# A change to a kernel

A Trainium2 kernel in raw Bass. Each change is traced through the code before it is run; then its result is given, and at the end why.

## The inputs

The reference program's inputs, by name, type and shape:

~~~text
x: float32 [2, 1024, 256]
ctx_1024: float32 [2, 77, 256]
L0_xattn_w_q: float32 [256, 256]
L0_xattn_w_k: float32 [256, 256]
L0_xattn_w_v: float32 [256, 256]
L0_xattn_w_o: float32 [256, 256]
L0_ffn_gate_w: float32 [8, 256]
L0_ffn_w1: float32 [8, 256, 256]
L0_ffn_w2: float32 [8, 256, 256]
L0_ffn_w3: float32 [8, 256, 256]
L0_ffn_sw1: float32 [256, 256]
L0_ffn_sw2: float32 [256, 256]
L0_ffn_sw3: float32 [256, 256]
L0_ffn_expert_bias: float32 [8]
~~~

## The kernel

This version passes the check below. Parts that the changes do not touch are left out, as marked.

~~~python
import numpy as np
import concourse.bass as bass
from concourse import mybir
F32 = mybir.dt.float32
F32R = mybir.dt.float32r
BF16 = mybir.dt.bfloat16
I32 = mybir.dt.int32
U32 = mybir.dt.uint32
ALU = mybir.AluOpType
ACT = mybir.ActivationFunctionType
AXX = mybir.AxisListType.X
P = 128
BATCH, SEQ, DIM = 2, 1024, 256
KEYS, HEADS = 77, 16
HD = DIM // HEADS
TOKENS = BATCH * SEQ
TILES = TOKENS // P
TILES_PER_BATCH = SEQ // P
KT = DIM // P
EXPERTS, TOPK = 8, 2
EPS = 1e-5
BANK = 512
HEADS_PER_BANK = 4
BANK_COLS = HEADS_PER_BANK * KEYS
HALF_COLS = HEADS * KEYS // 2
CHUNKS = -(-HEADS * KEYS // P)
PCOLS = CHUNKS * P
VHEADS = 3
VN = CHUNKS * VHEADS
HV = HD + 1
UP = 2 * DIM
EW = KT * UP + KT * DIM
PAD_TILES = 3
REGION = TOKENS + PAD_TILES * P
ROW = DIM + 3
ID_EVEN, SCORE, ID_ODD = DIM, DIM + 1, DIM + 2
RESULTS = TOPK * TOKENS
TILES_B = TOPK * TOKENS // P + EXPERTS - 1
SPLIT_STEPS = 12
SPLIT = EXPERTS * EW // SPLIT_STEPS
SUM_BUFS = 4
LIST_BUFS = 4
FIRST, LAST = -2, TILES + 1
ROUTE_LINKS, ROUTE_SCORES = 10, 8
LAST_ROUTE_MASK = 8
TABLE_TILES = 13
def head_base(c):
    return min(P * c // KEYS, HEADS - VHEADS)
def need(eng, semaphore, value):
    if not isinstance(value, int) or value > 0:
        eng.wait_ge(semaphore, value)
def live(known, shift):
    return known is None or 0 <= known + shift < TILES
def splitting(known):
    return known is None or 2 <= known < 2 + SPLIT_STEPS
def run_phase_a(eng, step):
    for i in range(FIRST, 4):
        step(i, i % 2, i, 0)
    for batch, (lo, hi) in enumerate(((4, TILES_PER_BATCH), (TILES_PER_BATCH, TILES - 2))):
        with eng.Fori(lo // 2, hi // 2) as turn:
            for par in range(2):
                step(turn * 2 + par, par, None, batch)
    for i in range(TILES - 2, LAST):
        step(i, i % 2, i, 1)
# ... lines 65 to 68 left out
        for buf in range(LIST_BUFS):
# ... lines 70 to 72 left out
def cols(n, width=DIM):
    return bass.ds(n * width, width)
def v3(t, a):
    return t.rearrange("p (a b) -> p a b", a=a)
def layer_kernel(nc, x, ctxt, wqt, wkt, wvt, wot, gatet, bias, wffn, out):
    def sb(name, n, dt=F32):
        return nc.alloc_sbuf_tensor(name, [P, n], dt)
    lists = nc.dram_tensor("lists", [EXPERTS * REGION + P, ROW], F32, kind="Internal").ap()
    value_rows = nc.dram_tensor("value_rows", [BATCH, HEADS * KEYS, HD], F32, kind="Internal").ap()
    results = nc.dram_tensor("results", [RESULTS + 2 * P, DIM], F32, kind="Internal").ap()
    resid = sb("resid", TILES * DIM)
    wq, wk, wv, wo = (sb(n, KT * DIM) for n in ("wq", "wk", "wv", "wo"))
# ... lines 85 to 87 left out
    bias_b = sb("bias_b", EXPERTS)
# ... lines 89 to 103 left out
    minus_half, silu_table = sb("minus_half", 1), sb("silu_table", 1)
    iota_e = sb("iota_e", EXPERTS)
# ... lines 106 to 109 left out
    ids = sb("ids", TILES * TOPK, I32)
    stats1, mv1, ve1, rstd1 = sb("stats1", 6), sb("mv1", 2), sb("ve1", 1), sb("rstd1", 1)
    stats2, mv2, ve2, rstd2 = sb("stats2", 6), sb("mv2", 2), sb("ve2", 1), sb("rstd2", 1)
# ... lines 113 to 118 left out
    attn, attn_t = sb("attn", DIM), sb("attn_t", DIM)
    xn2 = sb("xn2", 2 * (DIM + 1))
    x2_hi, x2_lo = sb("x2_hi", 2 * DIM, F32R), sb("x2_lo", 2 * DIM, F32R)
    act_s, silu_s, hid = sb("act_s", DIM), sb("silu_s", DIM), sb("hid", 2 * DIM)
    h_hi, h_lo = sb("h_hi", DIM, F32R), sb("h_lo", DIM, F32R)
    th8, score, ranked, top8 = (sb(n, EXPERTS) for n in ("th8", "score", "ranked", "top8"))
    top8_i = sb("top8_i", EXPERTS, U32)
    chosen_f = sb("chosen_f", TOPK)
    picked = sb("picked", TOPK * EXPERTS)
    mask_bf, mask_sum = sb("mask_bf", EXPERTS, BF16), sb("mask_sum", EXPERTS, BF16)
    onehot, picked_r = sb("onehot", 2 * TOPK * EXPERTS), sb("picked_r", TOPK * EXPERTS)
    scores2, ranks2 = sb("scores2", TILES * TOPK), sb("ranks2", TOPK)
    dest_f, dest = sb("dest_f", TOPK), sb("dest", 2 * TOPK, I32)
    row_space = sb("row_space", LIST_BUFS * ROW)
    scaled = list_rows = row_space
    v_raw = row_space[0:KEYS, 0:BATCH * DIM]
    v_rows = row_space[:, BATCH * DIM:BATCH * DIM + BATCH * CHUNKS * HD]
    counts, counts_i = sb("counts", EXPERTS), sb("counts_i", EXPERTS, I32)
# ... lines 137 to 143 left out
    psum = nc.alloc_psum_tensor("psum", [P, 8 * BANK], F32)
    bank = [psum[:, n * BANK:(n + 1) * BANK] for n in range(8)]
    o_b, q_b, t_b, h_b = bank[4:8]
# ... lines 147 to 149 left out
    s = {name: nc.alloc_semaphore(name) for name in (
# ... lines 151 to 159 left out
    split_in, scat = [s["split_in0"], s["split_in1"]], [s["scat0"], s["scat1"]]
    b_in, b_out = [s[f"b_in{n}"] for n in range(LIST_BUFS)], [s["b_out0"], s["b_out1"]]
    c_in = [s[f"c_in{n}"] for n in range(SUM_BUFS)]
    with nc.Block() as block:
# ... lines 164 to 221 left out
        def _(pool):
# ... lines 223 to 257 left out
            pool.iota(ids[:, :], pattern=[[P * TOPK, TILES], [1, TOPK]], base=0,
                      channel_multiplier=TOPK).then_inc(s["pads_done"], 1)
            def scatter(par):
                for k in range(TOPK):
                    n = par * TOPK + k
                    pool.indirect_dma_start(
                        lists, bass.IndirectOffsetOnAxis(ap=dest[:, n:n + 1], axis=0),
                        scaled[:, cols(n, ROW)], None).then_inc(scat[par], 16)
            def step(i, par, known, _):
                if live(known, -1):
                    pool.wait_ge(s["ln2_step"], 3 * i)
                    pool.tensor_tensor(rstd2[:, :], ve2[:, :], minus_half[:, :], ALU.pow).then_inc(s["pow2"], 1)
                if live(known, -3):
                    pool.wait_ge(s["scaled_done"], 3 * TOPK * (i - 2))
                    pool.wait_ge(s["dest_step"], 3 * (i - 2))
                if live(known, 2):
                    pool.wait_ge(s["ln1_step"], 3 * (i + 3))
                    pool.tensor_tensor(rstd1[:, :], ve1[:, :], minus_half[:, :], ALU.pow).then_inc(s["pow1"], 1)
                if live(known, -3):
                    if known == TILES + 1:
                        pool.wait_ge(s["pad_out"], 16 * (EXPERTS + 1))
                    scatter(1 - par)
                if known == -1:
                    pool.wait_ge(s["shared_hi"], 1)
                    pool.tensor_tensor(w_lo[:, cols(EXPERTS, EW)], w_stage[:, 0:EW],
                                       w_hi[:, cols(EXPERTS, EW)].bitcast(F32),
                                       ALU.subtract).then_inc(s["shared_lo"], 1)
                if splitting(known):
                    pool.wait_ge(s["split_hi"], i - 1)
                    pool.tensor_tensor(w_lo[:, cols(i - 2, SPLIT)], w_stage[:, cols(par, SPLIT)],
                                       w_hi[:, cols(i - 2, SPLIT)].bitcast(F32),
                                       ALU.subtract).then_inc(s["split_lo"], 1)
                if live(known, -2):
                    if known == 2:
                        pool.wait_ge(s["pads_done"], 6)
                    links = ROUTE_LINKS if known == TILES + 1 else ROUTE_SCORES
                    pool.wait_ge(s["route_step"], (i - 2) * ROUTE_LINKS + links)
                    need(pool, scat[par], (i - 2 - par) * 8 * TOPK)
                    for k in range(TOPK):
                        n = par * TOPK + k
                        a = n * ROW
                        score_k = scores2[:, cols((i - 2) * TOPK + k, 1)]
                        xs = xn2[:, cols(par, DIM + 1)]
                        pool.tensor_tensor(scaled[:, a:a + DIM], xs[:, 0:DIM],
                                           score_k.to_broadcast([P, DIM]), ALU.mult).then_inc(s["scaled_done"], 1)
                        pool.tensor_tensor(scaled[:, a + SCORE:a + SCORE + 1], xs[:, DIM:DIM + 1],
                                           score_k, ALU.mult).then_inc(s["scaled_done"], 1)
                        id_k = ids[:, cols((i - 2) * TOPK + k, 1)]
                        pool.tensor_copy(scaled[:, a + ID_EVEN:a + ID_ODD + 1:2].bitcast(I32),
                                         id_k.to_broadcast([P, 2])).then_inc(s["scaled_done"], 1)
            run_phase_a(pool, step)
            for i in (TILES + 1, TILES + 2):
                step(i, i % 2, i, 1)
            for j in range(TILES_B):
                par = j % 2
                pool.wait_ge(s["b_y"], j + 1)
                index = meta[:, 2 * j + par:2 * j + par + 1].bitcast(I32)
                pool.indirect_dma_start(
                    results, bass.IndirectOffsetOnAxis(ap=index, axis=0),
                    y_rows[:, cols(par)], None).then_inc(b_out[par], 16)
        @block.scalar
        def _(act):
# ... lines 320 to 338 left out
            def step(i, par, known, _):
                if live(known, -1):
                    act.wait_ge(s["ot_ps"], i)
                    act.activation(attn_t[:, :], q_b[:, 0:DIM], ACT.Copy).then_inc(s["ot_out"], 1)
                if live(known, 1):
                    act.wait_ge(s["t1_ps"], i + 2)
                    act.activation(xn_t[:, :], q_b[:, 0:DIM], ACT.Copy).then_inc(s["t1_out"], 1)
                if live(known, -2):
                    act.wait_ge(s["t2_ps"], i - 1)
                    act.activation(x2_hi[:, 0:DIM], t_b[:, 0:DIM], ACT.Copy).then_inc(s["x2_high"], 1)
                if live(known, 1):
                    act.wait_ge(s["q_ps"], i + 2)
                    act.activation(q_hi[:, :], q_b[:, 0:DIM], ACT.Copy).then_inc(s["q_high"], 1)
                if live(known, 0):
                    exponentials(i, 0)
                if live(known, -2):
                    act.wait_ge(s["h_ps"], i - 1)
                    need(act, s["silu_done"], i - 2)
                    act.activation(act_s[:, :], h_b[:, 0:DIM], ACT.Tanh, scale=0.5).then_inc(s["tanh_h"], 1)
                if live(known, 0):
                    exponentials(i, 1)
                if live(known, -2):
                    act.wait_ge(s["gate_ps"], i - 1)
                    act.activation(th8[:, :], t_b[:, 0:EXPERTS], ACT.Tanh, scale=0.5).then_inc(s["tanh_g"], 1)
                if live(known, 0):
                    for g in range(3):
                        act.wait_ge(s["pt_ps"], 3 * i + g + 1)
                        n = min(BANK, PCOLS - BANK * g)
                        act.activation(probs_t[:, BANK * g:BANK * g + n], bank[g][:, 0:n],
                                       ACT.Copy).then_inc(s["pt_out"], 1)
                if live(known, -2):
                    act.wait_ge(s["ht_ps"], i - 1)
                    act.activation(h_hi[:, :], t_b[:, 0:DIM], ACT.Copy).then_inc(s["h_high"], 1)
                if splitting(known):
                    act.wait_ge(split_in[par], (i - par) * 8)
                    act.activation(w_hi[:, cols(i - 2, SPLIT)], w_stage[:, cols(par, SPLIT)],
                                   ACT.Copy).then_inc(s["split_hi"], 1)
                if known == -1:
                    act.wait_ge(s["shared_in"], 16)
                    act.activation(w_hi[:, cols(EXPERTS, EW)], w_stage[:, 0:EW], ACT.Copy).then_inc(s["shared_hi"], 1)
            run_phase_a(act, step)
            act.wait_ge(s["t2_ps"], TILES)
            act.activation(x2_hi[:, 0:DIM], t_b[:, 0:DIM], ACT.Copy).then_inc(s["x2_high"], 1)
            act.wait_ge(s["gate_ps"], TILES)
            act.activation(th8[:, :], t_b[:, 0:EXPERTS], ACT.Tanh, scale=0.5).then_inc(s["tanh_g"], 1)
            act.wait_ge(s["h_ps"], TILES)
            act.wait_ge(s["silu_done"], TILES - 1)
            act.activation(act_s[:, :], h_b[:, 0:DIM], ACT.Tanh, scale=0.5).then_inc(s["tanh_h"], 1)
            act.wait_ge(s["ht_ps"], TILES)
            act.activation(h_hi[:, :], t_b[:, 0:DIM], ACT.Copy).then_inc(s["h_high"], 1)
            act.activation(silu_table[:, :], minus_half[:, :], ACT.Silu).then_inc(s["table_in"], 1)
            def x_high(j, par):
                act.wait_ge(s["b_t_ps"], j + 1)
                act.activation(x2_hi[:, cols(par)], q_b[:, 0:DIM], ACT.Copy).then_inc(s["b_x_high"], 1)
            def silu(j, par):
                act.wait_ge(s["b_h_ps"], j + 1)
                need(act, s["b_hid"], j)
                act.activation(act_s[:, :], hidden_b[par][:, 0:DIM], ACT.Silu).then_inc(s["b_silu"], 1)
            def step_b(j, buf, known):
                par = buf % 2
                act.wait_ge(s["b_ht_ps"], j + 1)
# ... lines 400 to 420 left out
        def _(dve):
            tt, stt, ts = dve.tensor_tensor, dve.scalar_tensor_tensor, dve.tensor_scalar
            def chain(semaphore, before):
                count = [0]
                def link(ins, until=True):
                    count[0] += 1
                    ins.then_inc(semaphore, 1)
                    if until:
                        dve.wait_ge(semaphore, before + count[0])
                return link
            def values(b):
                dve.wait_ge(s[f"v_in{b}"], 32)
                view = v3(vals[:, cols(b, VN * HV)], VN)
                rows = v3(v_rows[:, cols(b, CHUNKS * HD)], CHUNKS)
                for h in range(VHEADS):
                    tt(view[:, h::VHEADS, 0:HD], rows, val_mask[:, h::VHEADS].unsqueeze(2)
                       .to_broadcast([P, CHUNKS, HD]), ALU.mult).then_inc(s["v_done"], 1)
                dve.tensor_copy(view[:, :, HD:HV], val_mask[:, :].unsqueeze(2)).then_inc(s["v_done"], 1)
            def keys(b):
                for half in range(2):
                    for raw, part in ((k_raw_hi, k_hi), (k_raw_lo, k_lo)):
                        tt(v3(part[:, cols(b * 2 + half, BANK_COLS)], HEADS_PER_BANK),
                           raw[:, cols(half * BATCH + b, KEYS)].bitcast(F32).unsqueeze(1)
                           .to_broadcast([P, HEADS_PER_BANK, KEYS]),
                           head_mask[:, :].unsqueeze(2).to_broadcast([P, HEADS_PER_BANK, KEYS]),
                           ALU.mult).then_inc(s["k_masked"], 1)
            def less_max(g):
                tt(probs[:, cols(g, HALF_COLS)].rearrange("p (b h k) -> p b h k", b=2, k=KEYS),
                   score_view[:, 2 * g:2 * g + 2, :, :],
                   v3(row_max[:, cols(g, HEADS // 2)], 2).unsqueeze(3)
                   .to_broadcast([P, 2, HEADS_PER_BANK, KEYS]), ALU.subtract).then_inc(s["subbed"], 1)
            def step(i, par, known, _):
                if live(known, -3):
                    place = chain(s["dest_step"], (i - 3) * 3)
                    ranks = ranks2[:, :]
                    dve.wait_ge(s["rank_ps"], i - 2)
                    if known == TILES:
                        dve.tensor_copy(counts_i[:, :], t_b[:, EXPERTS:2 * EXPERTS]).then_inc(s["early_counts"], 1)
                    tt(v3(picked_r[:, :], TOPK), v3(onehot[:, cols(1 - par, TOPK * EXPERTS)], TOPK),
                       t_b[:, 0:EXPERTS].unsqueeze(1).to_broadcast([P, TOPK, EXPERTS]),
                       ALU.mult).then_inc(s["rank_read"], 1)
                if live(known, 0):
                    dve.wait_ge(s["s_ps"], i + 1)
                    dve.tensor_reduce(v3(row_max[:, :], 4), score_view, axis=AXX, op=ALU.max).then_inc(s["maxed"], 1)
                if live(known, -3):
                    dve.wait_ge(s["rank_read"], i - 2)
                    place(dve.tensor_reduce(ranks, v3(picked_r[:, :], TOPK), axis=AXX, op=ALU.add), until=False)
                if live(known, -2):
# ... lines 469 to 575 left out
                if known == FIRST:
# ... lines 577 to 581 left out
                    dve.wait_ge(s["gate_high"], 1)
                    tt(gate_lo[:, :], gate_raw[:, :], gate_hi[:, :].bitcast(F32), ALU.subtract).then_inc(s["gate_low"], 1)
                    dve.wait_ge(s["bias_in"], 16)
                    dve.wait_ge(s["filled"], 14)
                if known == 0:
                    keys(1)
                    values(1)
            run_phase_a(dve, step)
            last = TILES - 1
            def ranks_read(t, source):
                dve.wait_ge(s["rank_ps"], t + 1)
                tt(v3(picked_r[:, :], TOPK), v3(onehot[:, cols(t % 2, TOPK * EXPERTS)], TOPK),
                   source[:, 0:EXPERTS].unsqueeze(1).to_broadcast([P, TOPK, EXPERTS]),
                   ALU.mult).then_inc(s["rank_read"], 1)
                dve.wait_ge(s["rank_read"], t + 1)
            ranks_read(last - 1, t_b)
            place = chain(s["dest_step"], (last - 1) * 3)
            place(dve.tensor_reduce(ranks2[:, :], v3(picked_r[:, :], TOPK), axis=AXX, op=ALU.add))
            place(stt(dest_f[:, :], chosen_f[:, :], float(REGION), ranks2[:, :], ALU.mult, ALU.add), until=False)
            dve.wait_ge(s["x2_high"], TILES)
            tt(x2_lo[:, 0:DIM], t_b[:, 0:DIM], x2_hi[:, 0:DIM].bitcast(F32), ALU.subtract).then_inc(s["x2_low"], 1)
            dve.wait_ge(s["dest_step"], (last - 1) * 3 + 2)
            dve.wait_ge(s["scaled_done"], 3 * TOPK * last)
            place(dve.tensor_copy(dest[:, cols(1 - last % 2, TOPK)], dest_f[:, :]), until=False)
            link = chain(s["route_step"], last * ROUTE_LINKS)
            hot = onehot[:, cols(last % 2, TOPK * EXPERTS)]
            dve.wait_ge(s["tanh_g"], TILES)
            link(ts(score[:, :], th8[:, :], 0.5, 0.5, ALU.mult, ALU.add))
            link(tt(ranked[:, :], score[:, :], bias_b[:, :], ALU.add))
            link(dve.max(top8[:, :], ranked[:, :]))
            link(dve.max_index(top8_i[:, :], top8[:, :], ranked[:, :]))
            link(dve.tensor_copy(chosen_f[:, :], top8_i[:, 0:TOPK]))
            link(tt(v3(hot, TOPK), iota_e[:, :].unsqueeze(1).to_broadcast([P, TOPK, EXPERTS]),
                    chosen_f[:, :].unsqueeze(2).to_broadcast([P, TOPK, EXPERTS]), ALU.is_equal), until=False)
            link(tt(mask_sum[:, :], mask_sum[:, :], mask_bf[:, :], ALU.add))
            link(tt(mask_bf[:, :], hot[:, 0:EXPERTS], hot[:, EXPERTS:], ALU.add), until=False)
            link(tt(v3(picked[:, :], TOPK), v3(hot, TOPK),
                    score[:, :].unsqueeze(1).to_broadcast([P, TOPK, EXPERTS]), ALU.mult))
            link(dve.tensor_reduce(scores2[:, cols(last, TOPK)], v3(picked[:, :], TOPK), axis=AXX, op=ALU.add),
                 until=False)
            ranks_read(last, bank[1])
            place = chain(s["dest_step"], last * 3)
            place(dve.tensor_reduce(ranks2[:, :], v3(picked_r[:, :], TOPK), axis=AXX, op=ALU.add))
            place(stt(dest_f[:, :], chosen_f[:, :], float(REGION), ranks2[:, :], ALU.mult, ALU.add))
            dve.wait_ge(s["scaled_done"], 3 * TOPK * TILES)
            place(dve.tensor_copy(dest[:, cols(last % 2, TOPK)], dest_f[:, :]), until=False)
            dve.wait_ge(s["tanh_h"], TILES)
            stt(silu_s[:, :], act_s[:, :], 1.0, h_b[:, 0:DIM], ALU.add, ALU.mult).then_inc(s["silu_done"], 1)
            dve.wait_ge(s["silu_done"], TILES)
            stt(hid[:, 0:DIM], silu_s[:, :], 0.5, h_b[:, DIM:2 * DIM], ALU.mult, ALU.mult).then_inc(s["hid_done"], 1)
            link = chain(s["table_step"], 0)
            link(dve.tensor_copy(counts[:, :], bank[1][:, EXPERTS:2 * EXPERTS]))
            link(tt(v3(over[:, :], EXPERTS), counts[:, :].unsqueeze(2).to_broadcast([P, EXPERTS, TILES]),
                    iota_m[:, :].unsqueeze(1).to_broadcast([P, EXPERTS, TILES]), ALU.is_gt))
            link(dve.tensor_reduce(n_tiles[:, :], v3(over[:, :], EXPERTS), axis=AXX, op=ALU.add))
            dve.wait_ge(s["h_high"], TILES)
            tt(h_lo[:, :], t_b[:, 0:DIM], h_hi[:, :].bitcast(F32), ALU.subtract).then_inc(s["h_low"], 1)
            link(dve.tensor_tensor_scan(end_tile[:, :], ones_e[:, :], n_tiles[:, :], 0.0, ALU.mult, ALU.add))
            link(tt(v3(passed[:, :], TILES_B), iota_j[:, :].unsqueeze(2).to_broadcast([P, TILES_B, EXPERTS]),
                    end_tile[:, :].unsqueeze(1).to_broadcast([P, TILES_B, EXPERTS]), ALU.is_ge))
# ... lines 642 to 647 left out
            link(stt(row_f[:, :], row_f[:, :], float(P), before_f[:, :], ALU.mult, ALU.add))
            link(ts(row_i[:, :], row_f[:, :], float(EXPERTS * REGION), None, ALU.min), until=False)
            link(ts(column_i[:, :], expert_f[:, :], float(EXPERTS - 1), float(EW), ALU.min, ALU.mult), until=False)
            dve.wait_ge(s["y_ps"], TILES)
            x2 = resid[:, cols(last)]
            tt(x2, x2, h_b[:, 0:DIM], ALU.add).then_inc(s["acc_done"], 1)
            def x_low(j, par):
                dve.wait_ge(s["b_x_high"], j + 1)
                tt(x2_lo[:, cols(par)], q_b[:, 0:DIM], x2_hi[:, cols(par)].bitcast(F32),
                   ALU.subtract).then_inc(s["b_x_low"], 1)
            def keep_meta(j, buf):
                dve.wait_ge(s["b_t_ps"], j + 1)
                a = buf * ROW + (ID_EVEN, SCORE)[buf % 2]
                dve.tensor_copy(meta[:, cols(j, 2)].bitcast(I32),
                                list_rows[:, a:a + 2].bitcast(I32)).then_inc(s["b_meta"], 1)
            def hidden(j, par):
                dve.wait_ge(s["b_silu"], j + 1)
# ... lines 665 to 690 left out
        def _(pe):
            mm = pe.matmul
            def product(to, stationary, moving, start=True, stop=True):
                (ah, al), (bh, bl) = stationary, moving
                mm(to, ah, bl, start=start, stop=False)
                mm(to, al, bh, start=False, stop=False)
                return mm(to, ah, bh, start=False, stop=stop)
            def transposed(to, rows):
                for kt in range(KT):
                    last = pe.transpose(to[:, cols(kt, P)], rows[:, cols(kt, P)], ident[:, :])
                return last
# ... lines 702 to 709 left out
            def values():
                pe.wait_ge(s["wv_in"], 16)
                for b in range(BATCH):
                    for kt in range(KT):
                        last = mm(bank[0][0:KEYS, cols(b)], ctx_t[:, cols(kt * BATCH + b, KEYS)],
                                  wv[:, cols(kt)], start=kt == 0, stop=kt == KT - 1)
                last.then_inc(s["v_ps"], 1)
            def scores(half, batch):
                for r in range(2):
                    rows = slice(64 * r, 64 * r + 64)
                    q = [t[rows, cols(half, P)] for t in (q_hi, q_lo)]
                    k = [t[rows, cols(batch * 2 + half, BANK_COLS)] for t in (k_hi, k_lo)]
                    last = product(bank[2 * half + r][:, 0:BANK_COLS], q, k)
                return last
            def shared_gate_up():
                for kt in range(KT):
                    w = EXPERTS * EW + kt * UP
                    last = product(h_b, [t[:, cols(kt, P)] for t in (x2_hi, x2_lo)],
                                   [t[:, w:w + UP] for t in (w_hi, w_lo)],
                                   start=kt == 0, stop=kt == KT - 1)
                return last
            def shared_down():
                for kt in range(KT):
                    w = EXPERTS * EW + KT * UP + kt * DIM
                    last = product(h_b[:, 0:DIM], [t[:, cols(kt, P)] for t in (h_hi, h_lo)],
                                   [t[:, w:w + DIM] for t in (w_hi, w_lo)],
                                   start=kt == 0, stop=kt == KT - 1)
                return last
            def router():
                for kt in range(KT):
                    last = product(t_b[:, 0:EXPERTS], [t[:, cols(kt, P)] for t in (x2_hi, x2_lo)],
                                   [t[:, cols(kt, EXPERTS)] for t in (gate_hi, gate_lo)],
                                   start=kt == 0, stop=kt == KT - 1)
                return last
            def ranks(to):
                mm(to, upper[:, :], mask_bf[:, :], start=True, stop=False)
                return mm(to, ones[:, :], mask_sum[:, :], start=False, stop=True)
            def counts(to):
                mm(to[:, EXPERTS:2 * EXPERTS], ones[:, :], mask_sum[:, :], start=True, stop=False)
                mm(to[:, EXPERTS:2 * EXPERTS], ones[:, :], mask_bf[:, :], start=False, stop=True)
            def step(i, par, known, batch):
# ... lines 751 to 759 left out
                if live(known, -1):
                    pe.wait_ge(s["normed"], i)
                    transposed(q_b, attn).then_inc(s["ot_ps"], 1)
                if live(known, -3):
                    pe.wait_ge(s["route_step"], (i - 2) * ROUTE_LINKS)
                    if known == TILES:
                        counts(t_b)
                    ranks(t_b[:, 0:EXPERTS]).then_inc(s["rank_ps"], 1)
                if live(known, 0):
                    scores(1, batch).then_inc(s["s_ps"], 1)
                if live(known, 1):
# ... lines 771 to 773 left out
                    need(pe, s["ot_out"], i)
                    transposed(q_b, xn).then_inc(s["t1_ps"], 1)
                if live(known, -2):
                    pe.wait_ge(s["xn2_done"], i - 1)
                    need(pe, s["rank_read"], i - 2)
                    transposed(t_b, xn2[:, cols(par, DIM + 1)]).then_inc(s["t2_ps"], 1)
                if live(known, -1):
                    if known == 1:
                        pe.wait_ge(s["wo_in"], 16)
                    pe.wait_ge(s["ot_out"], i)
                    for kt in range(KT):
                        last = mm(o_b[:, 0:DIM], attn_t[:, cols(kt, P)], wo[:, cols(kt)],
                                  start=kt == 0, stop=kt == KT - 1)
                    last.then_inc(s["o_ps"], 1)
                if live(known, 1):
                    if known == -1:
                        pe.wait_ge(s["wq_in"], 16)
# ... lines 791 to 796 left out
                if live(known, -2):
                    if known == 2:
                        pe.wait_ge(s["shared_lo"], 1)
                        pe.wait_ge(s["gate_low"], 1)
                    pe.wait_ge(s["x2_low"], i - 1)
                    need(pe, s["acc_done"], i - 2)
                    shared_gate_up().then_inc(s["h_ps"], 1)
                    router().then_inc(s["gate_ps"], 1)
                if live(known, 0):
                    if known == 0:
                        pe.wait_ge(s["filled"], 14)
# ... lines 808 to 829 left out
                    last.then_inc(s["pv_ps"], 1)
                if live(known, -2):
                    pe.wait_ge(s["h_low"], i - 1)
                    shared_down().then_inc(s["y_ps"], 1)
            values()
            run_phase_a(pe, step)
            last_tile = TILES - 1
            pe.wait_ge(s["route_step"], last_tile * ROUTE_LINKS)
            ranks(t_b[:, 0:EXPERTS]).then_inc(s["rank_ps"], 1)
            pe.wait_ge(s["xn2_done"], TILES)
            pe.wait_ge(s["rank_read"], last_tile)
            transposed(t_b, xn2[:, cols(last_tile % 2, DIM + 1)]).then_inc(s["t2_ps"], 1)
            pe.wait_ge(s["x2_low"], TILES)
            router().then_inc(s["gate_ps"], 1)
            pe.wait_ge(s["acc_done"], last_tile)
            shared_gate_up().then_inc(s["h_ps"], 1)
            pe.wait_ge(s["route_step"], last_tile * ROUTE_LINKS + LAST_ROUTE_MASK)
            counts(bank[1])
            ranks(bank[1][:, 0:EXPERTS]).then_inc(s["rank_ps"], 1)
            pe.wait_ge(s["hid_done"], TILES)
            pe.wait_ge(s["tanh_g"], TILES)
            transposed(t_b, hid).then_inc(s["ht_ps"], 1)
            pe.wait_ge(s["h_low"], TILES)
            shared_down().then_inc(s["y_ps"], 1)
            pe.wait_ge(s["split_lo"], SPLIT_STEPS)
            pe.wait_ge(s["table_step"], TABLE_TILES)
            def rows_transposed(j):
                need(pe, s["b_x_low"], j)
                pe.wait_ge(b_in[j % LIST_BUFS], 16 * (j // LIST_BUFS + 1))
                transposed(q_b, list_rows[:, cols(j % LIST_BUFS, ROW)]).then_inc(s["b_t_ps"], 1)
            def first_column(j):
                return pe.value_load(column_i[0:1, j:j + 1], min_val=0, max_val=(EXPERTS - 1) * EW)
# ... lines 862 to 891 left out
_OUT = ((BATCH, SEQ, DIM), "float32")
def _partition_first(w_t):
    n = w_t.shape[-1]
    return np.ascontiguousarray(w_t.reshape(KT, P, n).transpose(1, 0, 2).reshape(P, KT * n))
def kernel(**inputs):
# ... lines 897 to 901 left out
    def expert(w1, w3, w2):
        up = _partition_first(np.concatenate([w1.T, w3.T], axis=1))
        return np.concatenate([up, _partition_first(w2.T)], axis=1)
# ... lines 905 to 918 left out
    args = [nc.dram_tensor(n, v.shape, mybir.dt.from_np(v.dtype), kind="ExternalInput").ap()
            for n, v in arrays.items()]
    out = nc.dram_tensor("out_x", (TOKENS, DIM), mybir.dt.from_np(np.dtype(_OUT[1])), kind="ExternalOutput").ap()
# ... lines 922 to 925 left out
~~~

## The check

Each version is built for the chip and then run in the instruction-level simulator with its race detector on. The run must end, and the outputs must be finite and agree with the reference within bounds. A version can fail by a data race, a semaphore race, a deadlock, NaN or inf, wrong values, a read of memory that it has not written, or a refusal by the build. The simulator fills memory that was never written with NaN and refuses most reads of bytes that still belong to an earlier tile.

## Change 1, to the kernel above

~~~diff
--- before.py
+++ after.py
@@ -40,7 +40,8 @@
 SPLIT = EXPERTS * EW // SPLIT_STEPS
 SUM_BUFS = 4
 LIST_BUFS = 4
-FIRST, LAST = -2, TILES + 1
+FIRST, LAST = -2, TILES
+TILE_A, TILE_B = TILES - 2, TILES - 1
 ROUTE_LINKS, ROUTE_SCORES = 10, 8
 LAST_ROUTE_MASK = 8
 TABLE_TILES = 13
@@ -263,6 +264,21 @@
                     pool.indirect_dma_start(
                         lists, bass.IndirectOffsetOnAxis(ap=dest[:, n:n + 1], axis=0),
                         scaled[:, cols(n, ROW)], None).then_inc(scat[par], 16)
+            def scale_rows(t, par, links):
+                pool.wait_ge(s["route_step"], t * ROUTE_LINKS + links)
+                need(pool, scat[par], (t - par) * 8 * TOPK)
+                for k in range(TOPK):
+                    n = par * TOPK + k
+                    a = n * ROW
+                    score_k = scores2[:, cols(t * TOPK + k, 1)]
+                    xs = xn2[:, cols(par, DIM + 1)]
+                    pool.tensor_tensor(scaled[:, a:a + DIM], xs[:, 0:DIM],
+                                       score_k.to_broadcast([P, DIM]), ALU.mult).then_inc(s["scaled_done"], 1)
+                    pool.tensor_tensor(scaled[:, a + SCORE:a + SCORE + 1], xs[:, DIM:DIM + 1],
+                                       score_k, ALU.mult).then_inc(s["scaled_done"], 1)
+                    pool.tensor_copy(scaled[:, a + ID_EVEN:a + ID_ODD + 1:2].bitcast(I32),
+                                     ids[:, cols(t * TOPK + k, 1)].to_broadcast([P, 2])
+                                     ).then_inc(s["scaled_done"], 1)
             def step(i, par, known, _):
                 if live(known, -1):
                     pool.wait_ge(s["ln2_step"], 3 * i)
@@ -274,8 +290,6 @@
                     pool.wait_ge(s["ln1_step"], 3 * (i + 3))
                     pool.tensor_tensor(rstd1[:, :], ve1[:, :], minus_half[:, :], ALU.pow).then_inc(s["pow1"], 1)
                 if live(known, -3):
-                    if known == TILES + 1:
-                        pool.wait_ge(s["pad_out"], 16 * (EXPERTS + 1))
                     scatter(1 - par)
                 if known == -1:
                     pool.wait_ge(s["shared_hi"], 1)
@@ -290,24 +304,17 @@
                 if live(known, -2):
                     if known == 2:
                         pool.wait_ge(s["pads_done"], 6)
-                    links = ROUTE_LINKS if known == TILES + 1 else ROUTE_SCORES
-                    pool.wait_ge(s["route_step"], (i - 2) * ROUTE_LINKS + links)
-                    need(pool, scat[par], (i - 2 - par) * 8 * TOPK)
-                    for k in range(TOPK):
-                        n = par * TOPK + k
-                        a = n * ROW
-                        score_k = scores2[:, cols((i - 2) * TOPK + k, 1)]
-                        xs = xn2[:, cols(par, DIM + 1)]
-                        pool.tensor_tensor(scaled[:, a:a + DIM], xs[:, 0:DIM],
-                                           score_k.to_broadcast([P, DIM]), ALU.mult).then_inc(s["scaled_done"], 1)
-                        pool.tensor_tensor(scaled[:, a + SCORE:a + SCORE + 1], xs[:, DIM:DIM + 1],
-                                           score_k, ALU.mult).then_inc(s["scaled_done"], 1)
-                        id_k = ids[:, cols((i - 2) * TOPK + k, 1)]
-                        pool.tensor_copy(scaled[:, a + ID_EVEN:a + ID_ODD + 1:2].bitcast(I32),
-                                         id_k.to_broadcast([P, 2])).then_inc(s["scaled_done"], 1)
+                    scale_rows(i - 2, par, ROUTE_SCORES)
             run_phase_a(pool, step)
-            for i in (TILES + 1, TILES + 2):
-                step(i, i % 2, i, 1)
+            pool.wait_ge(s["ln2_step"], 3 * TILES)
+            pool.tensor_tensor(rstd2[:, :], ve2[:, :], minus_half[:, :], ALU.pow).then_inc(s["pow2"], 1)
+            for t, links in ((TILE_A, ROUTE_SCORES), (TILE_B, ROUTE_LINKS), (TILES, None)):
+                pool.wait_ge(s["dest_step"], 3 * t)
+                if t > TILE_A:
+                    pool.wait_ge(s["pad_out"], 16 * (EXPERTS + 1))
+                scatter((t - 1) % 2)
+                if links:
+                    scale_rows(t, t % 2, links)
             for j in range(TILES_B):
                 par = j % 2
                 pool.wait_ge(s["b_y"], j + 1)
@@ -377,15 +384,23 @@
                     act.wait_ge(s["shared_in"], 16)
                     act.activation(w_hi[:, cols(EXPERTS, EW)], w_stage[:, 0:EW], ACT.Copy).then_inc(s["shared_hi"], 1)
             run_phase_a(act, step)
-            act.wait_ge(s["t2_ps"], TILES)
-            act.activation(x2_hi[:, 0:DIM], t_b[:, 0:DIM], ACT.Copy).then_inc(s["x2_high"], 1)
-            act.wait_ge(s["gate_ps"], TILES)
-            act.activation(th8[:, :], t_b[:, 0:EXPERTS], ACT.Tanh, scale=0.5).then_inc(s["tanh_g"], 1)
-            act.wait_ge(s["h_ps"], TILES)
+            def copied(to, source, ready, value, done):
+                act.wait_ge(s[ready], value)
+                act.activation(to, source, ACT.Copy).then_inc(s[done], 1)
+            def tanh(to, source, ready, value, done):
+                act.wait_ge(s[ready], value)
+                act.activation(to, source, ACT.Tanh, scale=0.5).then_inc(s[done], 1)
+            copied(attn_t[:, :], q_b[:, 0:DIM], "ot_ps", TILES, "ot_out")
+            copied(x2_hi[:, cols(0)], t_b[:, 0:DIM], "t2_ps", TILES - 1, "x2_high")
+            tanh(th8[:, :], t_b[:, 0:EXPERTS], "gate_ps", TILES - 1, "tanh_g")
+            tanh(act_s[:, :], h_b[:, 0:DIM], "h_ps", TILES - 1, "tanh_h")
+            copied(x2_hi[:, cols(1)], q_b[:, 0:DIM], "t2_ps", TILES, "x2_high")
+            act.wait_ge(s["route_step"], TILE_A * ROUTE_LINKS + 1)
+            tanh(th8[:, :], t_b[:, 0:EXPERTS], "gate_ps", TILES, "tanh_g")
             act.wait_ge(s["silu_done"], TILES - 1)
-            act.activation(act_s[:, :], h_b[:, 0:DIM], ACT.Tanh, scale=0.5).then_inc(s["tanh_h"], 1)
-            act.wait_ge(s["ht_ps"], TILES)
-            act.activation(h_hi[:, :], t_b[:, 0:DIM], ACT.Copy).then_inc(s["h_high"], 1)
+            tanh(act_s[:, :], bank[0][:, 0:DIM], "h_ps", TILES, "tanh_h")
+            copied(h_hi[:, :], t_b[:, 0:DIM], "ht_ps", TILES - 1, "h_high")
+            copied(h_hi[:, :], q_b[:, 0:DIM], "ht_ps", TILES, "h_high")
             act.activation(silu_table[:, :], minus_half[:, :], ACT.Silu).then_inc(s["table_in"], 1)
             def x_high(j, par):
                 act.wait_ge(s["b_t_ps"], j + 1)
@@ -454,8 +469,6 @@
                     place = chain(s["dest_step"], (i - 3) * 3)
                     ranks = ranks2[:, :]
                     dve.wait_ge(s["rank_ps"], i - 2)
-                    if known == TILES:
-                        dve.tensor_copy(counts_i[:, :], t_b[:, EXPERTS:2 * EXPERTS]).then_inc(s["early_counts"], 1)
                     tt(v3(picked_r[:, :], TOPK), v3(onehot[:, cols(1 - par, TOPK * EXPERTS)], TOPK),
                        t_b[:, 0:EXPERTS].unsqueeze(1).to_broadcast([P, TOPK, EXPERTS]),
                        ALU.mult).then_inc(s["rank_read"], 1)
@@ -587,55 +600,94 @@
                     keys(1)
                     values(1)
             run_phase_a(dve, step)
-            last = TILES - 1
             def ranks_read(t, source):
                 dve.wait_ge(s["rank_ps"], t + 1)
                 tt(v3(picked_r[:, :], TOPK), v3(onehot[:, cols(t % 2, TOPK * EXPERTS)], TOPK),
                    source[:, 0:EXPERTS].unsqueeze(1).to_broadcast([P, TOPK, EXPERTS]),
                    ALU.mult).then_inc(s["rank_read"], 1)
                 dve.wait_ge(s["rank_read"], t + 1)
-            ranks_read(last - 1, t_b)
-            place = chain(s["dest_step"], (last - 1) * 3)
-            place(dve.tensor_reduce(ranks2[:, :], v3(picked_r[:, :], TOPK), axis=AXX, op=ALU.add))
-            place(stt(dest_f[:, :], chosen_f[:, :], float(REGION), ranks2[:, :], ALU.mult, ALU.add), until=False)
-            dve.wait_ge(s["x2_high"], TILES)
-            tt(x2_lo[:, 0:DIM], t_b[:, 0:DIM], x2_hi[:, 0:DIM].bitcast(F32), ALU.subtract).then_inc(s["x2_low"], 1)
-            dve.wait_ge(s["dest_step"], (last - 1) * 3 + 2)
-            dve.wait_ge(s["scaled_done"], 3 * TOPK * last)
-            place(dve.tensor_copy(dest[:, cols(1 - last % 2, TOPK)], dest_f[:, :]), until=False)
-            link = chain(s["route_step"], last * ROUTE_LINKS)
-            hot = onehot[:, cols(last % 2, TOPK * EXPERTS)]
-            dve.wait_ge(s["tanh_g"], TILES)
-            link(ts(score[:, :], th8[:, :], 0.5, 0.5, ALU.mult, ALU.add))
-            link(tt(ranked[:, :], score[:, :], bias_b[:, :], ALU.add))
-            link(dve.max(top8[:, :], ranked[:, :]))
-            link(dve.max_index(top8_i[:, :], top8[:, :], ranked[:, :]))
-            link(dve.tensor_copy(chosen_f[:, :], top8_i[:, 0:TOPK]))
-            link(tt(v3(hot, TOPK), iota_e[:, :].unsqueeze(1).to_broadcast([P, TOPK, EXPERTS]),
-                    chosen_f[:, :].unsqueeze(2).to_broadcast([P, TOPK, EXPERTS]), ALU.is_equal), until=False)
-            link(tt(mask_sum[:, :], mask_sum[:, :], mask_bf[:, :], ALU.add))
-            link(tt(mask_bf[:, :], hot[:, 0:EXPERTS], hot[:, EXPERTS:], ALU.add), until=False)
-            link(tt(v3(picked[:, :], TOPK), v3(hot, TOPK),
-                    score[:, :].unsqueeze(1).to_broadcast([P, TOPK, EXPERTS]), ALU.mult))
-            link(dve.tensor_reduce(scores2[:, cols(last, TOPK)], v3(picked[:, :], TOPK), axis=AXX, op=ALU.add),
-                 until=False)
-            ranks_read(last, bank[1])
-            place = chain(s["dest_step"], last * 3)
-            place(dve.tensor_reduce(ranks2[:, :], v3(picked_r[:, :], TOPK), axis=AXX, op=ALU.add))
-            place(stt(dest_f[:, :], chosen_f[:, :], float(REGION), ranks2[:, :], ALU.mult, ALU.add))
-            dve.wait_ge(s["scaled_done"], 3 * TOPK * TILES)
-            place(dve.tensor_copy(dest[:, cols(last % 2, TOPK)], dest_f[:, :]), until=False)
-            dve.wait_ge(s["tanh_h"], TILES)
-            stt(silu_s[:, :], act_s[:, :], 1.0, h_b[:, 0:DIM], ALU.add, ALU.mult).then_inc(s["silu_done"], 1)
-            dve.wait_ge(s["silu_done"], TILES)
-            stt(hid[:, 0:DIM], silu_s[:, :], 0.5, h_b[:, DIM:2 * DIM], ALU.mult, ALU.mult).then_inc(s["hid_done"], 1)
+            def places(t):
+                place = chain(s["dest_step"], t * 3)
+                place(dve.tensor_reduce(ranks2[:, :], v3(picked_r[:, :], TOPK), axis=AXX, op=ALU.add))
+                place(stt(dest_f[:, :], chosen_f[:, :], float(REGION), ranks2[:, :], ALU.mult, ALU.add))
+                dve.wait_ge(scat[t % 2], 16 * TOPK * (t // 2))
+                place(dve.tensor_copy(dest[:, cols(t % 2, TOPK)], dest_f[:, :]), until=False)
+            def low_part(to, source, high, ready, value, done):
+                dve.wait_ge(s[ready], value)
+                tt(to, source, high.bitcast(F32), ALU.subtract).then_inc(s[done], 1)
+            def scores_of(t, link):
+                dve.wait_ge(s["tanh_g"], t + 1)
+                link(ts(score[:, :], th8[:, :], 0.5, 0.5, ALU.mult, ALU.add))
+                link(tt(ranked[:, :], score[:, :], bias_b[:, :], ALU.add))
+            def experts_of(t, link):
+                hot = onehot[:, cols(t % 2, TOPK * EXPERTS)]
+                link(dve.max(top8[:, :], ranked[:, :]))
+                link(dve.max_index(top8_i[:, :], top8[:, :], ranked[:, :]))
+                link(dve.tensor_copy(chosen_f[:, :], top8_i[:, 0:TOPK]))
+                link(tt(v3(hot, TOPK), iota_e[:, :].unsqueeze(1).to_broadcast([P, TOPK, EXPERTS]),
+                        chosen_f[:, :].unsqueeze(2).to_broadcast([P, TOPK, EXPERTS]), ALU.is_equal))
+            def picks_of(t, link):
+                link(tt(v3(picked[:, :], TOPK), v3(onehot[:, cols(t % 2, TOPK * EXPERTS)], TOPK),
+                        score[:, :].unsqueeze(1).to_broadcast([P, TOPK, EXPERTS]), ALU.mult))
+                link(dve.tensor_reduce(scores2[:, cols(t, TOPK)], v3(picked[:, :], TOPK), axis=AXX, op=ALU.add),
+                     until=False)
+            def mask_of(t, link):
+                hot = onehot[:, cols(t % 2, TOPK * EXPERTS)]
+                dve.wait_ge(s["rank_ps"], t)
+                link(tt(mask_sum[:, :], mask_sum[:, :], mask_bf[:, :], ALU.add))
+                link(tt(mask_bf[:, :], hot[:, 0:EXPERTS], hot[:, EXPERTS:], ALU.add), until=False)
+            def gated(t, source):
+                dve.wait_ge(s["tanh_h"], t + 1)
+                stt(silu_s[:, :], act_s[:, :], 1.0, source[:, 0:DIM], ALU.add, ALU.mult).then_inc(s["silu_done"], 1)
+                dve.wait_ge(s["silu_done"], t + 1)
+                stt(hid[:, cols(t % 2)], silu_s[:, :], 0.5, source[:, DIM:2 * DIM],
+                    ALU.mult, ALU.mult).then_inc(s["hid_done"], 1)
+            def shared_added(t, source):
+                dve.wait_ge(s["y_ps"], t + 1)
+                acc = resid[:, cols(t)]
+                tt(acc, acc, source[:, 0:DIM], ALU.add).then_inc(s["acc_done"], 1)
+            dve.wait_ge(s["rank_ps"], TILE_A)
+            dve.tensor_copy(counts_i[:, :], t_b[:, EXPERTS:2 * EXPERTS]).then_inc(s["early_counts"], 1)
+            ranks_read(TILE_A - 1, t_b)
+            low_part(x2_lo[:, cols(0)], t_b[:, 0:DIM], x2_hi[:, cols(0)], "x2_high", TILES - 1, "x2_low")
+            places(TILE_A - 1)
+            x1 = resid[:, cols(TILE_B)]
+            norm = chain(s["ln2_step"], TILE_B * 3)
+            dve.wait_ge(s["o_ps"], TILES)
+            tt(x1, x1, o_b[:, 0:DIM], ALU.add).then_inc(s["x1_done"], 1)
+            dve.wait_ge(s["x1_done"], TILES)
+            norm(dve.bn_stats(stats2[:, :], x1))
+            norm(dve.bn_aggr(mv2[:, :], stats2[:, :]))
+            norm(ts(ve2[:, :], mv2[:, 1:2], EPS, None, ALU.add), until=False)
+            link_a = chain(s["route_step"], TILE_A * ROUTE_LINKS)
+            scores_of(TILE_A, link_a)
+            dve.wait_ge(s["pow2"], TILES)
+            dve.wait_ge(s["scaled_done"], 3 * TOPK * TILE_A)
+            ts(xn2[:, (TILE_B % 2) * (DIM + 1):(TILE_B % 2) * (DIM + 1) + DIM], x1, mv2[:, 0:1], rstd2[:, :],
+               ALU.subtract, ALU.mult).then_inc(s["xn2_done"], 1)
+            experts_of(TILE_A, link_a)
+            picks_of(TILE_A, link_a)
+            mask_of(TILE_A, link_a)
+            low_part(x2_lo[:, cols(1)], q_b[:, 0:DIM], x2_hi[:, cols(1)], "x2_high", TILES, "x2_low")
+            ranks_read(TILE_A, bank[1])
+            places(TILE_A)
+            link_b = chain(s["route_step"], TILE_B * ROUTE_LINKS)
+            gated(TILE_A, h_b)
+            scores_of(TILE_B, link_b)
+            experts_of(TILE_B, link_b)
+            mask_of(TILE_B, link_b)
+            picks_of(TILE_B, link_b)
+            ranks_read(TILE_B, bank[2])
+            places(TILE_B)
+            low_part(h_lo[:, :], t_b[:, 0:DIM], h_hi[:, :], "h_high", TILES - 1, "h_low")
+            gated(TILE_B, bank[0])
+            shared_added(TILE_A, h_b)
             link = chain(s["table_step"], 0)
-            link(dve.tensor_copy(counts[:, :], bank[1][:, EXPERTS:2 * EXPERTS]))
+            link(dve.tensor_copy(counts[:, :], bank[2][:, EXPERTS:2 * EXPERTS]))
             link(tt(v3(over[:, :], EXPERTS), counts[:, :].unsqueeze(2).to_broadcast([P, EXPERTS, TILES]),
                     iota_m[:, :].unsqueeze(1).to_broadcast([P, EXPERTS, TILES]), ALU.is_gt))
             link(dve.tensor_reduce(n_tiles[:, :], v3(over[:, :], EXPERTS), axis=AXX, op=ALU.add))
-            dve.wait_ge(s["h_high"], TILES)
-            tt(h_lo[:, :], t_b[:, 0:DIM], h_hi[:, :].bitcast(F32), ALU.subtract).then_inc(s["h_low"], 1)
+            low_part(h_lo[:, :], q_b[:, 0:DIM], h_hi[:, :], "h_high", TILES, "h_low")
             link(dve.tensor_tensor_scan(end_tile[:, :], ones_e[:, :], n_tiles[:, :], 0.0, ALU.mult, ALU.add))
             link(tt(v3(passed[:, :], TILES_B), iota_j[:, :].unsqueeze(2).to_broadcast([P, TILES_B, EXPERTS]),
                     end_tile[:, :].unsqueeze(1).to_broadcast([P, TILES_B, EXPERTS]), ALU.is_ge))
@@ -648,9 +700,7 @@
             link(stt(row_f[:, :], row_f[:, :], float(P), before_f[:, :], ALU.mult, ALU.add))
             link(ts(row_i[:, :], row_f[:, :], float(EXPERTS * REGION), None, ALU.min), until=False)
             link(ts(column_i[:, :], expert_f[:, :], float(EXPERTS - 1), float(EW), ALU.min, ALU.mult), until=False)
-            dve.wait_ge(s["y_ps"], TILES)
-            x2 = resid[:, cols(last)]
-            tt(x2, x2, h_b[:, 0:DIM], ALU.add).then_inc(s["acc_done"], 1)
+            shared_added(TILE_B, bank[0])
             def x_low(j, par):
                 dve.wait_ge(s["b_x_high"], j + 1)
                 tt(x2_lo[:, cols(par)], q_b[:, 0:DIM], x2_hi[:, cols(par)].bitcast(F32),
@@ -721,23 +771,28 @@
                     k = [t[rows, cols(batch * 2 + half, BANK_COLS)] for t in (k_hi, k_lo)]
                     last = product(bank[2 * half + r][:, 0:BANK_COLS], q, k)
                 return last
-            def shared_gate_up():
+            def projected():
+                for kt in range(KT):
+                    last = mm(o_b[:, 0:DIM], attn_t[:, cols(kt, P)], wo[:, cols(kt)],
+                              start=kt == 0, stop=kt == KT - 1)
+                last.then_inc(s["o_ps"], 1)
+            def shared_gate_up(to, buf):
                 for kt in range(KT):
                     w = EXPERTS * EW + kt * UP
-                    last = product(h_b, [t[:, cols(kt, P)] for t in (x2_hi, x2_lo)],
+                    last = product(to, [t[:, cols(buf * KT + kt, P)] for t in (x2_hi, x2_lo)],
                                    [t[:, w:w + UP] for t in (w_hi, w_lo)],
                                    start=kt == 0, stop=kt == KT - 1)
                 return last
-            def shared_down():
+            def shared_down(to):
                 for kt in range(KT):
                     w = EXPERTS * EW + KT * UP + kt * DIM
-                    last = product(h_b[:, 0:DIM], [t[:, cols(kt, P)] for t in (h_hi, h_lo)],
+                    last = product(to[:, 0:DIM], [t[:, cols(kt, P)] for t in (h_hi, h_lo)],
                                    [t[:, w:w + DIM] for t in (w_hi, w_lo)],
                                    start=kt == 0, stop=kt == KT - 1)
                 return last
-            def router():
+            def router(buf):
                 for kt in range(KT):
-                    last = product(t_b[:, 0:EXPERTS], [t[:, cols(kt, P)] for t in (x2_hi, x2_lo)],
+                    last = product(t_b[:, 0:EXPERTS], [t[:, cols(buf * KT + kt, P)] for t in (x2_hi, x2_lo)],
                                    [t[:, cols(kt, EXPERTS)] for t in (gate_hi, gate_lo)],
                                    start=kt == 0, stop=kt == KT - 1)
                 return last
@@ -762,8 +817,6 @@
                     transposed(q_b, attn).then_inc(s["ot_ps"], 1)
                 if live(known, -3):
                     pe.wait_ge(s["route_step"], (i - 2) * ROUTE_LINKS)
-                    if known == TILES:
-                        counts(t_b)
                     ranks(t_b[:, 0:EXPERTS]).then_inc(s["rank_ps"], 1)
                 if live(known, 0):
                     scores(1, batch).then_inc(s["s_ps"], 1)
@@ -781,10 +834,7 @@
                     if known == 1:
                         pe.wait_ge(s["wo_in"], 16)
                     pe.wait_ge(s["ot_out"], i)
-                    for kt in range(KT):
-                        last = mm(o_b[:, 0:DIM], attn_t[:, cols(kt, P)], wo[:, cols(kt)],
-                                  start=kt == 0, stop=kt == KT - 1)
-                    last.then_inc(s["o_ps"], 1)
+                    projected()
                 if live(known, 1):
                     if known == -1:
                         pe.wait_ge(s["wq_in"], 16)
@@ -800,8 +850,8 @@
                         pe.wait_ge(s["gate_low"], 1)
                     pe.wait_ge(s["x2_low"], i - 1)
                     need(pe, s["acc_done"], i - 2)
-                    shared_gate_up().then_inc(s["h_ps"], 1)
-                    router().then_inc(s["gate_ps"], 1)
+                    shared_gate_up(h_b, 0).then_inc(s["h_ps"], 1)
+                    router(0).then_inc(s["gate_ps"], 1)
                 if live(known, 0):
                     if known == 0:
                         pe.wait_ge(s["filled"], 14)
@@ -830,27 +880,40 @@
                     last.then_inc(s["pv_ps"], 1)
                 if live(known, -2):
                     pe.wait_ge(s["h_low"], i - 1)
-                    shared_down().then_inc(s["y_ps"], 1)
+                    shared_down(h_b).then_inc(s["y_ps"], 1)
             values()
             run_phase_a(pe, step)
-            last_tile = TILES - 1
-            pe.wait_ge(s["route_step"], last_tile * ROUTE_LINKS)
+            pe.wait_ge(s["route_step"], TILE_A * ROUTE_LINKS)
+            counts(t_b)
             ranks(t_b[:, 0:EXPERTS]).then_inc(s["rank_ps"], 1)
+            pe.wait_ge(s["normed"], TILES)
+            transposed(q_b, attn).then_inc(s["ot_ps"], 1)
+            pe.wait_ge(s["xn2_done"], TILES - 1)
+            pe.wait_ge(s["rank_read"], TILE_A)
+            transposed(t_b, xn2[:, cols(TILE_A % 2, DIM + 1)]).then_inc(s["t2_ps"], 1)
+            pe.wait_ge(s["ot_out"], TILES)
+            projected()
+            pe.wait_ge(s["x2_low"], TILES - 1)
+            router(0).then_inc(s["gate_ps"], 1)
+            pe.wait_ge(s["acc_done"], TILE_A)
+            shared_gate_up(h_b, 0).then_inc(s["h_ps"], 1)
             pe.wait_ge(s["xn2_done"], TILES)
-            pe.wait_ge(s["rank_read"], last_tile)
-            transposed(t_b, xn2[:, cols(last_tile % 2, DIM + 1)]).then_inc(s["t2_ps"], 1)
+            transposed(q_b, xn2[:, cols(TILE_B % 2, DIM + 1)]).then_inc(s["t2_ps"], 1)
+            pe.wait_ge(s["route_step"], TILE_B * ROUTE_LINKS)
+            ranks(bank[1][:, 0:EXPERTS]).then_inc(s["rank_ps"], 1)
             pe.wait_ge(s["x2_low"], TILES)
-            router().then_inc(s["gate_ps"], 1)
-            pe.wait_ge(s["acc_done"], last_tile)
-            shared_gate_up().then_inc(s["h_ps"], 1)
-            pe.wait_ge(s["route_step"], last_tile * ROUTE_LINKS + LAST_ROUTE_MASK)
-            counts(bank[1])
-            ranks(bank[1][:, 0:EXPERTS]).then_inc(s["rank_ps"], 1)
-            pe.wait_ge(s["hid_done"], TILES)
-            pe.wait_ge(s["tanh_g"], TILES)
-            transposed(t_b, hid).then_inc(s["ht_ps"], 1)
-            pe.wait_ge(s["h_low"], TILES)
-            shared_down().then_inc(s["y_ps"], 1)
+            pe.wait_ge(s["tanh_g"], TILES - 1)
+            router(1).then_inc(s["gate_ps"], 1)
+            shared_gate_up(bank[0], 1).then_inc(s["h_ps"], 1)
+            pe.wait_ge(s["route_step"], TILE_B * ROUTE_LINKS + LAST_ROUTE_MASK)
+            counts(bank[2])
+            ranks(bank[2][:, 0:EXPERTS]).then_inc(s["rank_ps"], 1)
+            for t, rows_b, to in ((TILE_A, t_b, h_b), (TILE_B, q_b, bank[0])):
+                pe.wait_ge(s["hid_done"], t + 1)
+                pe.wait_ge(s["tanh_g"], TILES)
+                transposed(rows_b, hid[:, cols(t % 2)]).then_inc(s["ht_ps"], 1)
+                pe.wait_ge(s["h_low"], t + 1)
+                shared_down(to).then_inc(s["y_ps"], 1)
             pe.wait_ge(s["split_lo"], SPLIT_STEPS)
             pe.wait_ge(s["table_step"], TABLE_TILES)
             def rows_transposed(j):
~~~

### Trace

1. The hunks in order, with TILES = 16, TILE_A = 14, TILE_B = 15.
- Constants: LAST becomes 16, so `run_phase_a` ends at i = 15 and step 16 moves into tails.
- Pool: `scale_rows` factored out (scaled, scores2, ids, xn2, `scaled_done`). The tail is rewritten, with scatters of tiles 13, 14, 15.
- Act: the tail handles tiles 14 and 15 (attn_t, x2_hi halves 0/1, th8, act_s, h_hi from t_b, q_b, h_b, bank 0).
- DVE: early counts move out of the step. The tail is rewritten with `places`, `mask_of`, `gated`, and the last tile uses banks 0, 2 and q_b.
- PE: helpers take a destination and buffer. The tail is rewritten.

2. Do the chain bases match after step 15? DVE step 15 places tile 12, leaving `dest_step` at 39. `places(13)` gives 40 to 42. Tile 13 ended at route 140, and `link_a` starts at 140. `norm` starts at `ln2_step` 45, and pool waits for 48. They match.

3. Early counts: PE waits for route 140, runs `counts(t_b)`, then ranks, giving `rank_ps` 14. DVE waits for `rank_ps` 14, copies columns 8 to 15, then `ranks_read(13, t_b)`. The masks hold tiles 0 to 13, as before. PE overwrites t_b only after `rank_read` 14, which the same in-order DVE queue increments after the copy.

4. t_b and q_b for tile 14. q_b takes attn of tile 15 after `ot_out` 15 was waited for in step 15; act copies it, `ot_out` 16. t_b takes xn2 of tile 14, act makes `x2_high` 15, DVE makes `x2_low` 15, and `router(0)` waits for that before writing t_b. Gate/up into h_b waits for `acc_done` 14. The old last step added tile 14, so step 15 adds tile 13 and the value is reachable.

5. Is act_s safe for tile 14, where the `silu_done` 14 wait is gone? `h_ps` 15 follows `acc_done` 14, and DVE added tile 13 only after its silu. That order holds. For tile 15, `silu_done` 15 is explicit.

6. Route links. Tile 14: two scores, four experts, picks 7 and 8, masks 9 and 10. Pool waits for 148, which covers scores2; PE waits for 150, which covers the masks. Tile 15: masks are 7 and 8, picks 9 and 10. PE waits for 158 and pool for 160. `mask_of` waits for `rank_ps` t before altering masks PE has used. th8 of tile 15 is written only after route 141, when score has read it.

7. Norm of tile 15: `x1_done` 16, two waited links, ve2, pool pow at `ln2_step` 48, DVE waits for `pow2` 16. xn2 half 1 is overwritten only after `scaled_done` 84, so pool has finished reading tile 13. Pool's 84th increment comes from step 15 and needs nothing from this tail.

8. Could the engines stall each other? PE reaches `h_ps` 15, then `xn2_done` 16, route 150, `x2_low` 16, `tanh_g` 15. DVE offers these before `gated(14)`. Act gives `tanh_h` 15, then `x2_high` 16, then `tanh_g` 16, then waits for `silu_done` 15, which `gated(14)` gives. `h_high` 15 needs `hid_done` 15, already given, and precedes `gated(15)` on DVE. Then `y_ps` 15, `ht_ps` 16, `h_high` 16, `h_low` 16, `y_ps` 16. No cycle in the printed lines.

9. Bank reuse. Bank 0 takes 512 columns of fp32, one bank. Its down projection waits for `h_low` 16, after `gated(15)` has read both halves. q_b takes hid of tile 15 after `x2_low` 16. h_hi is rewritten after `ht_ps` 16, which follows `h_low` 15 and tile 14's down product. Bank 2 keeps counts in columns 8 to 15; the later ranks start clears bits, not data. The waits freeing banks 0 to 2 after attention lie in left-out PE lines. DVE's `x_low` of block 0 follows `shared_added(15)`, so a consumer of `b_x_low` sees bank 0 free.

10. Dest buffers: `places(13)` waits for scat[1] at 192, six odd tiles (1 to 11) times 32. `places(14)` waits for scat[0] at 224, seven even tiles. `places(15)` waits for scat[1] at 224, which includes tile 13. Each count is the exact total issuable then, so the overwrite of dest is ordered and no foreign increment meets the wait.

11. What orders the scaled rows before their scatter? The removed waits are, on pool, `pool.wait_ge(s["scaled_done"], 3 * TOPK * (i - 2))` and, on DVE before the dest copy, `dve.wait_ge(s["scaled_done"], 3 * TOPK * last)` and the TILES one. The pool tail now has only `pool.wait_ge(s["dest_step"], 3 * t)` before `scatter((t - 1) % 2)`, plus `pad_out` for later tiles.
Trace t = 15. Pool at t = 14 runs `scale_rows(14, 0, ROUTE_SCORES)`: six instructions write scaled slots 0 and 1, raising `scaled_done` from 84 to 90. Then it waits for `dest_step` 45 and issues two indirect DMAs reading those slots. `dest_step` 45 comes from `places(14)`, whose waits are its own links and scat[0] 224, behind `ranks_read(14, bank[1])`, which waits for `rank_ps` 15 and `rank_read` 15. None depends on `scaled_done` 90. `pad_out` descends from the early counts of tiles 0 to 13, so it does not either.

12. Is pool program order enough? In the Trainium skill's GPSIMD reference, consecutive Pool instructions are not a barrier between the eight cores: completion gates what waits on the semaphore, and other cores may still be writing the previous output. The DMA reads all 128 partitions through separate queues, with descriptors built by a pair of cores. The kernel itself waits on pool for `pads_done` 6 before reading ids that pool's own iota wrote. Program order does not close this.

13. The other two scatters. Tile 13 (t = 14): the DVE wait for 84 stands after `places(13)`, so `dest_step` 42 does not carry it. `ln2_step` 48 is raised before that DVE wait too, so no semaphore path carries `scaled_done` 84 to this scatter. Only the intervening pow separates them on the queue. Tile 15 (t = 16): `dest_step` 48 waits for scat[1] 224, tile 13's scatter, not `scaled_done` 96. All three scatters lack the edge.

14. Weighing: arithmetic, link counts and bank reuse hold on the printed lines. The one fault is the lost `scaled_done` edge between pool's writes of scaled and the DMAs reading them, first met at tile 13's scatter. Values may still come out right when the writes finish early, but a race detector should report unordered accesses. The remaining doubt is whether the detector counts a pool-issued DMA as ordered behind earlier pool compute. The forecast is a data race on row_space.

Verdict before the run: it fails with a data race (chance of passing: 30 in 100).

### Result

The version failed with a data race.

~~~text
RaceCondition: Single-core race (core 0)
READ(row_space) without proper synchronization with prior op WRITE(row_space) which is Pool instruction #199, but this READ is only synchronized with Pool instructions through #196. The current op is SDMA packets on SWDGE queue 0 (qPoolDynamic) engines 0,1,2,3,4,5,6,7,8,9,10,11,12,13,14,15 (#26 on engine 0).
Prior Instruction I-901 :  PL TensorTensor wait:S[scat1]>=192 out=[dt.float32@row_space_set+518:[[1036, 128], [1, 256]]] in=[dt.float32@xn2_set+257:[[514, 128], [1, 256]], dt.float32@scores2_set+26:[[32, 128], [0, 256]]] op=AluOpType.mult  update:S[scaled_done]++1
Current Instruction I-912 :  PL DMACopy out=[dt.float32@lists_set:[[259, 19584], [1, 259]]] in=[dt.float32@row_space_set+518:[[1036, 128], [1, 259]], dt.int32@dest_set+2:[[4, 128], [1, 1]], R[Pool_last_index_910]] queue=qPoolDynamic mode=Copy oob_is_err=True cce_op=AluOpType.bypass single_packet=False ant_dge_precooked=False  update:S[scat1]+=16
~~~

## Trying a fix

Steps 11 to 13 found it: I-901 (Pool #199, offset 518, scores2+26) is tile 13's write; I-912 reads it, synchronized only through Pool #196. The shared tail loop needs a `scaled_done` wait of 84, 90 and 96 before its three scatters.

~~~diff
--- before.py
+++ after.py
@@ -310,4 +310,5 @@
             pool.tensor_tensor(rstd2[:, :], ve2[:, :], minus_half[:, :], ALU.pow).then_inc(s["pow2"], 1)
             for t, links in ((TILE_A, ROUTE_SCORES), (TILE_B, ROUTE_LINKS), (TILES, None)):
+                pool.wait_ge(s["scaled_done"], 3 * TOPK * t)
                 pool.wait_ge(s["dest_step"], 3 * t)
                 if t > TILE_A:
~~~

Each tile makes six increments, so 84, 90 and 96 are exactly the totals before the scatters of tiles 13, 14 and 15, all from earlier Pool instructions. The wait closes each read of row_space and adds no dependence on another engine, hence no cycle. The first race stopped the run early: the reuse of banks 0 to 2 and of row_space by the later list loads rests partly on left-out lines. That leaves a modest risk. Chance of passing: 85 in 100.

The patched version passed the check.

The pass confirms that the one wait suffices for the check; the patched version was not run on a chip. It cures the fault: each tail scatter now follows its own rows' completed writes. It gives up only the freedom to issue a scatter before those writes end, which was the fault. A DVE wait for `scaled_done` at `3 * TOPK * (t + 1)` ahead of the dest copy in `places` should also serve, as in the old tail; it was not run. The remark about banks and list loads guessed at left-out lines.

## Why change 1 failed

The deciding rule is that program order on Pool does not cover a DMA's read of what Pool wrote; an order after the writes' completion is needed, which a wait on their semaphore gives. The Trainium skill's GPSIMD page says that completion gates only what waits on it, and that other cores may still be writing. Whether a chip would scatter stale rows is not shown here. Before the change, `step` ran at i = 16, 17 and 18 with its own `scaled_done` wait.

The trace in hindsight. Steps 11 to 13 decided it, and step 13 named the reported pair. One statement in step 11 is false: "The removed waits are, on pool" followed by the wait with `(i - 2)`. That line stays in `step`; what vanished is its execution at i = 16, 17 and 18. Step 8 is also wrong that DVE offers `tanh_g` 15: act raises it, in the `tanh` into `th8` that waits for `gate_ps` 15. Act does so ahead of `gated(14)`, so no cycle follows. The result settles step 14's doubt: a Pool-issued DMA is not counted as ordered behind earlier Pool compute. The races of tiles 14 and 15 follow from the same lines but were not run separately. Step 11's origin of `pad_out`, and step 9's freeing of banks and consumers of `b_x_low`, rested on left-out lines; the patched version's pass shows no fault there.

To carry over. When the last trips of a Pool loop are peeled into a hand-written tail, check that every DMA in it is still ordered after the completion of the Pool writes it reads, by its own wait, by an explicit Pool drain ahead of it or through a wait on another engine; neither queue order nor the index's own semaphore supplies that by itself.
